# A change to a kernel

A Trainium2 kernel in Tile. Each change is traced through the code before it is run; then its result is given, and at the end why.

## The reference

~~~python
import numpy as np
import jax
import jax.numpy as jnp
def _softmax(x, axis=-1):
    return jax.nn.softmax(x, axis=axis)
def _gelu(x):
    return jax.nn.gelu(x, approximate=True)
def _silu(x):
    return jax.nn.silu(x)
def _sigmoid(x):
    return jax.nn.sigmoid(x)
def _layernorm(x, axis=-1, eps=1e-5):
    m = jnp.mean(x, axis=axis, keepdims=True)
    v = jnp.var(x, axis=axis, keepdims=True)
    return (x - m) / jnp.sqrt(v + eps)
def _scatter_add(tgt, idx, src, axis=0):
    return tgt.at[idx].add(src)
def _segment_sum(src, seg, n):
    return jax.ops.segment_sum(src, seg, n)
kernel_name = 'mk_adj_preln_d1_adj_1024_03d2e8'
def setup_inputs(seed: int = 0):
    np.random.seed(seed)
    _w = jnp.asarray
    def _rec_inputs():
        import jax
        import jax.numpy as jnp
        _gk = jax.random.key(seed)
        x = 7.22e-05 + 1 * jax.random.normal(jax.random.fold_in(_gk, 1), (3327, 1024), jnp.float32)
        _a = jax.random.bernoulli(jax.random.fold_in(_gk, 2), 0.00240457, (3327, 3327))
        _a = jnp.logical_or(_a, jnp.swapaxes(_a, -1, -2))
        _a = jnp.logical_or(_a, jnp.eye(3327, dtype=bool))
        adj = _a.astype(jnp.int32)
        return x, adj
    x, adj = _rec_inputs()
    def _L0_gnn_setup():
        import jax, jax.numpy as jnp
        import numpy as np
        N, D, O = (8192, 1024, 1024)
        key = jax.random.key(seed)
        ks = jax.random.split(key, 6)
        s = 1.0 / np.sqrt(D)
        x = jax.random.normal(ks[0], (N, D), dtype=jnp.float32)
        adj = jax.random.randint(ks[1], (N, N), 0, 2, dtype=jnp.int32)
        Wf = jax.random.normal(ks[2], (D, D), dtype=jnp.float32) * s
        Wg = jax.random.normal(ks[3], (D, D), dtype=jnp.float32) * s
        W = jax.random.normal(ks[4], (D, O), dtype=jnp.float32) * s
        bf = jnp.zeros((D,), dtype=jnp.float32)
        bg = jnp.zeros((D,), dtype=jnp.float32)
        bW = jnp.zeros((O,), dtype=jnp.float32)
        return {'x': x, 'adj': adj, 'Wf': Wf, 'bf': bf, 'Wg': Wg, 'bg': bg, 'W': W, 'bW': bW}
    _L0_gnn_all = _L0_gnn_setup()
    _L0_gnn_in = {k: v for k, v in _L0_gnn_all.items() if k in ('Wf', 'bf', 'Wg', 'bg', 'W', 'bW', )}
    del _L0_gnn_all
    return {
        "x": x,
        "adj": adj,
        "L0_gnn_Wf": _L0_gnn_in["Wf"],
        "L0_gnn_bf": _L0_gnn_in["bf"],
        "L0_gnn_Wg": _L0_gnn_in["Wg"],
        "L0_gnn_bg": _L0_gnn_in["bg"],
        "L0_gnn_W": _L0_gnn_in["W"],
        "L0_gnn_bW": _L0_gnn_in["bW"],
    }
def reference(x, adj, L0_gnn_Wf, L0_gnn_bf, L0_gnn_Wg, L0_gnn_bg, L0_gnn_W, L0_gnn_bW):
    import jax
    import jax.numpy as jnp
    def _L0_gnn_ref(x, adj, Wf, bf, Wg, bg, W, bW):
        import jax, jax.numpy as jnp
        import numpy as np
        N, D, O = (8192, 1024, 1024)
        NEG = jnp.float32(-9000000000000000.0)
        f = x @ Wf + bf
        g = x @ Wg + bg
        e = jax.nn.relu(f @ g.T)
        scores = jnp.where(adj > 0, e, NEG)
        attention = jax.nn.softmax(scores, axis=1)
        x_W = x @ W + bW
        return attention @ x_W
    h = jnp.maximum(_layernorm(x, axis=-1), 0.0)
    x = x + _L0_gnn_ref(h, adj, L0_gnn_Wf, L0_gnn_bf, L0_gnn_Wg, L0_gnn_bg, L0_gnn_W, L0_gnn_bW)
    return x
~~~

## The kernel

This version passes the check below. Parts that the changes do not touch are left out, as marked.

~~~python
from contextlib import ExitStack, contextmanager
import concourse.bass as bass
import concourse.tile as tile
from concourse import mybir
from concourse.masks import make_identity, make_lower_triangular, make_upper_triangular
from concourse._compat import with_exitstack
FP = mybir.dt.float32
I32 = mybir.dt.int32
AF = mybir.ActivationFunctionType
ALU = mybir.AluOpType
AX = mybir.AxisListType
PSUM = bass.MemoryType.PSUM
# ... lines 13 to 15 left out
EPS = 1e-5
BF = mybir.dt.bfloat16
SEG = 16
KM = 40
KL = 24
MORE = 2
NBIN = 48
CAPS = [37, 25, 23, 22, 21, 21, 20, 20, 19, 19, 18, 18, 17, 17, 17, 16, 16, 15, 15, 15, 14, 14, 13, 13, 12, 11]
ORDER = [24, 15, *range(15), *range(16, 24), 25]
# ... lines 25 to 28 left out
LAG = 2
# ... lines 30 to 42 left out
):
    nc = tc.nc
    N, D = x.shape
    O = W.shape[1]
    P = 128
    CB = 512
    KD = D // P
    NT = (N + P - 1) // P
    NB = (N + CB - 1) // CB
    TPB = CB // P
    OH = O // CB
# ... lines 54 to 58 left out
    const = ctx.enter_context(tc.tile_pool(name="const", bufs=1))
    big = ctx.enter_context(tc.tile_pool(name="big", bufs=1))
    dram = ctx.enter_context(tc.tile_pool(name="dram", bufs=1, space=DRAM))
    ident = const.tile([P, P], FP, name="ident")
    make_identity(nc, ident)
    eps = const.tile([P, 1], FP, name="eps")
# ... lines 65 to 70 left out
    with tc.tile_pool(name="weights", bufs=2) as wpool:
# ... lines 72 to 76 left out
        with tc.tile_pool(name="ln", bufs=3) as ln, tc.tile_pool(name="lnc", bufs=1) as lnc, tc.tile_pool(
            name="p_tr", bufs=3, space=PSUM
        ) as p_tr, tc.tile_pool(name="p_xw", bufs=4, space=PSUM) as p_xw:
            bW_sb = lnc.tile([P, O], FP, name="bW_sb")
            def normed_T(t):
                n = rows(t)
                xt = ln.tile([P, D], FP, name="xt")
                nc.sync.dma_start(xt[:n], x[t * P : t * P + n, :])
                st = ln.tile([P, D // CB, 6], FP, name="st")
# ... lines 86 to 121 left out
            W_sb = load_weight(W, "W_sb")
# ... lines 123 to 131 left out
        with tc.tile_pool(name="stage", bufs=2) as stage, tc.tile_pool(
# ... lines 133 to 165 left out
    small = ctx.enter_context(tc.tile_pool(name="small", bufs=4))
    p_s = ctx.enter_context(tc.tile_pool(name="p_s", bufs=2, space=PSUM))
    p_t = ctx.enter_context(tc.tile_pool(name="p_t", bufs=2, space=PSUM))
    p_o = ctx.enter_context(tc.tile_pool(name="p_o", bufs=1, space=PSUM))
# ... lines 170 to 256 left out
def edge_path(ctx: ExitStack, tc: tile.TileContext, x, adj, Wf, bf, Wg, bg, W, bW, out, flag):
    nc = tc.nc
    N, D = x.shape
    O = W.shape[1]
    P = 128
    CB = 512
    KD = D // P
    QB = 342
    QW = 3 * QB
    NT = (N + P - 1) // P
    OH = O // CB
    SW = -(-N // SEG)
    PW = KL + 1
# ... lines 270 to 275 left out
    const = ctx.enter_context(tc.tile_pool(name="const", bufs=1))
    wts = ctx.enter_context(tc.tile_pool(name="wts", bufs=1))
    wgpool = ctx.enter_context(tc.tile_pool(name="wg", bufs=1))
    dram = ctx.enter_context(tc.tile_pool(name="dram", bufs=1, space=DRAM))
    hd = dram.tile([N, D], FP, name="hd")
    pd = dram.tile([N, PW], I32, name="pd")
    cd = dram.tile([N, SEG * 8], FP, name="cd")
    ident = const.tile([P, P], FP, name="ident")
    make_identity(nc, ident)
    iotak = const.tile([P, KM], FP, name="iotak")
    nc.gpsimd.iota(iotak, pattern=[[1, KM]], base=0, channel_multiplier=0, allow_small_or_imprecise_dtypes=True)
    bads = const.tile([P, 3], FP, name="bads")
    nc.gpsimd.memset(bads, 0.0)
    perm = const.tile([P, NT], I32, name="perm")
    final = const.tile([P, 1], I32, name="final")
    A_sb = wts.tile([P, KD, QW], FP, name="A_sb")
    vb = wts.tile([P, QW], FP, name="vb")
    qpool = ctx.enter_context(tc.tile_pool(name="q", bufs=2))
    def gather(to, table, idx, **kw):
        return nc.gpsimd.indirect_dma_start(
            out=to,
            out_offset=None,
            in_=table,
            in_offset=bass.IndirectOffsetOnAxis(ap=idx, axis=0),
            **kw,
        )
    with ExitStack() as part1:
        pool1 = lambda name, bufs, **kw: part1.enter_context(tc.tile_pool(name=name, bufs=bufs, **kw))
        ln = pool1("ln", 6)
        wT = pool1("wT", 2)
        c1 = pool1("c1", 1)
        lnj = pool1("lnj", 1)
        cpool = pool1("cand", 2)
        candp = pool1("candp", 4)
        kpool = pool1("key", 5)
        p_tr = pool1("p_tr", 2, space=PSUM)
        p_mm = pool1("p_mm", 4, space=PSUM)
        p_c = pool1("p_c", 1, space=PSUM)
        HW = SEG // 2 * SW
# ... lines 315 to 329 stand in the diff
        bgT = c1.tile([P, KD], FP, name="bgT")
        rs, xs, stats, cands = {}, {}, {}, {}
        def load_adj(t, parts=((0, N),)):
            n = rows(t)
            r = rs[t] = kpool.tile([P, N], FP, name="r")
            for c0, c1_ in parts:
                for b, m in pieces(t):
                    nc.sync.dma_start(r.bitcast(I32)[b : b + m, c0:c1_], adj[t * P + b : t * P + b + m, c0:c1_])
        def load_x(t):
            xt = xs[t] = ln.tile([P, D], FP, name="xt")
            for b, m in pieces(t):
                nc.sync.dma_start(xt[b : b + m], x[t * P + b : t * P + b + m, :])
        def load_w(w, c):
            nc.sync.dma_start(A_sb[:, c, :D], w[c * P : (c + 1) * P, :])
        def degrees(t, parts=((0, N),)):
            n, r = rows(t), rs[t]
            a = r.bitcast(I32)
            for i, (b, e) in enumerate(parts):
                to = deg[:n, t : t + 1] if not i else half[:n]
                nc.scalar.activation(r[:n, b:e], a[:n, b:e], AF.Sign, accum_out=to)
                if i:
                    nc.scalar.activation(deg[:n, t : t + 1], deg[:n, t : t + 1], AF.Identity, bias=half[:n])
        def keys(t, eng):
            n, r = rows(t), rs[t]
            for b, e in HALVES:
                eng.tensor_mul(r[:n, b:e], r[:n, b:e], iotaj[:n, b:e])
        def measured(t, on_vector):
            n, xt = rows(t), xs[t]
            stats[t] = ln.tile([P, 1], FP, name="nmr"), ln.tile([P, 1], FP, name="rstd")
            if on_vector:
                st = lnj.tile([P, D // CB, 6], FP, name="st")
                for c in range(D // CB):
                    nc.vector.bn_stats(st[:n, c, :], xt[:n, c * CB : (c + 1) * CB])
                xs[t, 0] = mv = ln.tile([P, 2], FP, name="mv")
                nc.vector.bn_aggr(mv[:n], st[:n])
        def rooted(t):
            n, xt = rows(t), xs[t]
            nmr, rstd = stats[t]
            if (t, 0) in xs:
                mv = xs[t, 0]
                nc.scalar.activation(nmr[:n], mv[:n, 0:1], AF.Copy, scale=-1.0)
                nc.scalar.activation(rstd[:n], mv[:n, 1:2], AF.Sqrt, bias=eps[:n])
            else:
                sums = lnj.tile([P, 2], FP, name="sums")
                j = lnj.tile([P, D], BF, name="lnj")
                nc.scalar.activation(j[:n], xt[:n], AF.Copy, accum_out=sums[:n, 0:1])
                nc.scalar.activation(nmr[:n], sums[:n, 0:1], AF.Copy, scale=-1.0 / D)
                j = lnj.tile([P, D], BF, name="lnj")
                nc.scalar.activation(j[:n], xt[:n], AF.Square, bias=nmr[:n], accum_out=sums[:n, 1:2])
                nc.scalar.activation(rstd[:n], sums[:n, 1:2], AF.Sqrt, bias=eps[:n], scale=1.0 / D)
        def inverted(t):
            rstd = stats[t][1]
            nc.vector.reciprocal(rstd[: rows(t)], rstd[: rows(t)])
        def scaled(t):
            n, xt = rows(t), xs[t]
            nmr, rstd = stats[t]
            nc.scalar.activation(nmr[:n], nmr[:n], AF.Copy, scale=rstd[:n])
            nc.scalar.activation(xt[:n], xt[:n], AF.Relu, bias=nmr[:n], scale=rstd[:n])
        def store_h(t):
            for b, m in pieces(t):
                nc.sync.dma_start(hd[t * P + b : t * P + b + m, :], xs[t][b : b + m])
        def store_left(t):
            for b, m in pieces(t):
                nc.sync.dma_start(cd[t * P + b : t * P + b + m, :], cands[t][b : b + m])
        def store_lists(t0, t1):
            full = min(t1, N // P)
            if full > t0:
                nc.sync.dma_start(
                    pd[t0 * P : full * P, :].rearrange("(t p) k -> p t k", p=P), pay[:, t0:full, :]
                )
            if t1 > full:
                for b, m in pieces(full):
                    nc.sync.dma_start(pd[full * P + b : full * P + b + m, :], pay[b : b + m, full, :])
        def segments(t, s0, s1):
            n, r = rows(t), rs[t]
            if not s0:
                cands[t] = candp.tile([P, SEG * 8], FP, name="cand")
            for s in range(s0, s1):
                nc.vector.max(cands[t][:n, s * 8 : s * 8 + 8], r[:n, s * SW : min(N, (s + 1) * SW)])
        def listed(t):
            n, cand = rows(t), cands[t]
            u = t % BATCH if t < NT - 2 else 0
            lst = held[:, NBIN + u * KL : NBIN + (u + 1) * KL]
            nc.vector.tensor_scalar(
                pos[:n], cand[:n], 0.0, None, op0=ALU.is_gt, op1=ALU.add, accum_out=cnt[:n, t : t + 1]
            )
            for i in range(0, KL, 8):
                nc.vector.max(lst[:n, i : i + 8], cand[:n])
                if i + 8 < KL:
                    nc.vector.match_replace(cand[:n], lst[:n, i : i + 8], cand[:n], 0.0)
            if t >= NT - 2 or u == BATCH - 1:
                nc.vector.tensor_scalar(
                    pay[:n, t - u : t + 1, :KL],
                    held[:n, NBIN : NBIN + (u + 1) * KL].rearrange("p (t k) -> p t k", k=KL),
                    1.0, -1.0, op0=ALU.max, op1=ALU.add,
                )
        def one_hot(t0, t1):
            n = rows(t0)
            nc.vector.tensor_tensor(
                oh[:n, t0:t1, :],
                iotad[:n, None, :].to_broadcast([n, t1 - t0, NBIN]),
                deg[:n, t0:t1, None].to_broadcast([n, t1 - t0, NBIN]),
                op=ALU.is_equal,
            )
        def before(t):
            nc.tensor.matmul(pre, tri, oh[:, t, :], start=(t == 0), stop=False, skip_group_check=True)
        def after(t):
            nc.tensor.matmul(pre, low, oh[:, t, :], start=False, stop=(t == NT - 1), skip_group_check=True)
        def placed(t):
            n = rows(t)
            hit = cpool.tile([P, NBIN], FP, name="hit")
            nc.vector.scalar_tensor_tensor(
                hit[:n], pre[:n], 1.0, oh[:n, t, :], op0=ALU.mult, op1=ALU.mult, accum_out=rp[:n, t : t + 1]
            )
        emptied1 = []
        def empty():
            while emptied1:
                emptied1.pop(0)()
        def transposed(to, wr):
            for g in range(0, KD, 4):
                ps = p_tr.tile([P, 4, P], FP, name="ps_tr")
                for k in range(4):
                    nc.tensor.transpose(ps[:, k, :], wr[:, (g + k) * P : (g + k + 1) * P], ident)
                emptied1.append(lambda g=g, ps=ps: nc.scalar.copy(to[:, g : g + 4, :], ps))
        WfTs = {}
        def factor(c):
            WfTs[c] = wT.tile([P, KD, P], FP, name="WfT")
            transposed(WfTs[c], A_sb[:, c, :D])
        def factor_b():
            WfTs[KD] = wT.tile([P, KD, P], FP, name="WfT")
            nc.scalar.copy(WfTs[KD], bfT[:, :, None].to_broadcast([P, KD, P]))
        def product(c, o):
            ps = p_mm.tile([P, CB], FP, name="ps_A")
            for k in range(KD):
                nc.tensor.matmul(
                    ps[:, :QB], WfTs[c][:, k, :], WgT[:, k, o : o + QB], start=(k == 0), stop=(k == KD - 1)
                )
            to = A_sb[:, c, o : o + QB] if c < KD else vb[:, o : o + QB]
            emptied1.append(lambda: nc.scalar.copy(to, ps[:, :QB]))
        steps = []
        for c in [KD, *range(KD)]:
            nxt = 0 if c == KD else c + 1
            steps.append((product, c, 0))
            if nxt < KD:
                steps.append((factor, nxt))
            steps += [(product, c, QB), (product, c, 2 * QB)]
        S0, S1 = 4, 22
        plan = {i: [] for i in range(NT)}
# ... lines 478 to 491 stand in the diff
            load_adj(2)
            load_w(Wg, 2)
            load_w(Wg, 3)
            load_adj(3)
            load_adj(4)
            for c in range(4, KD):
                load_w(Wg, c)
            degrees(0, HALVES)
# ... lines 500 to 544 stand in the diff
                        empty()
# ... lines 546 to 551 stand in the diff
                for t in of(at_scale, i):
                    scaled(t)
                segments(i, SEG // 2, SEG)
                if i + 5 < NT:
                    load_adj(i + 5)
# ... lines 557 to 585 stand in the diff
                    store_lists(i - BATCH, i)
# ... lines 587 to 624 stand in the diff
            above = work[:, : NT * NBIN].rearrange("p (t d) -> p t d", d=NBIN)
            wide = work.bitcast(BF)[:, 2 * NT * NBIN :]
            ohs, place, slots = (
                wide[:, o * NT * NT : (o + w) * NT * NT] for o, w in ((0, 1), (1, 2), (3, 1))
            )
            ohs = ohs.rearrange("p (t s) -> p t s", s=NT)
            place = place.rearrange("p (t a s) -> p t a s", a=2, s=NT)
            slots = slots.rearrange("p (t s) -> p t s", s=NT)
            ohp = kpool.tile([P, N], FP, name="r").bitcast(BF)[:, : NT * P].rearrange("p (t d) -> p t d", d=P)
            incl = c1.tile([P, NBIN], FP, name="incl")
# ... lines 635 to 640 stand in the diff
            nc.vector.tensor_add(ranki, rank, rp)
            lo = c1.tile([P, NT], I32, name="lo")
# ... lines 643 to 654 stand in the diff
            nc.vector.tensor_tensor(
# ... lines 656 to 699 stand in the diff
            segments(last, 0, SEG)
            listed(last)
            store_lists(last, NT)
            store_left(last)
            over = c1.tile([P, 1], FP, name="over")
            nc.vector.tensor_scalar(over, part, float(rows(NT - 1)), float(N), op0=ALU.is_ge, op1=ALU.mult)
            nc.vector.tensor_tensor(final, perm[:, NT - 1 : NT], over, op=ALU.add)
            ne = c1.tile([P, NT], FP, name="ne")
            nc.vector.tensor_tensor(ne, deg, cnt, op=ALU.not_equal)
            nc.vector.tensor_reduce(bads[:, 0:1], ne, AX.X, ALU.max)
            nc.vector.tensor_scalar(ne, deg, 1.0, None, op0=ALU.is_lt)
            nc.vector.tensor_reduce(bads[:, 1:2], ne, AX.X, ALU.max)
            nc.vector.tensor_tensor(slots, ohs, caps[:, None, :].to_broadcast([P, NT, NT]), op=ALU.mult)
            has = c1.tile([P, NT], FP, name="has")
            nc.vector.tensor_reduce(has, slots, AX.X, ALU.add)
            nc.vector.scalar_tensor_tensor(ne, has, 1.0, deg, op0=ALU.max, op1=ALU.is_lt)
            nc.vector.tensor_reduce(bads[:, 2:3], ne, AX.X, ALU.max)
    bWb = ctx.enter_context(tc.tile_pool(name="bW", bufs=1, reuse_waits="tile")).tile([P, O], FP, name="bWb")
    nc.sync.dma_start(bWb, bW[None, :].to_broadcast([P, O]))
    psp = ctx.enter_context(tc.tile_pool(name="ps", bufs=3, reuse_waits="tile"))
    gpool = ctx.enter_context(tc.tile_pool(name="G", bufs=26, reuse_waits="tile"))
    mpool = ctx.enter_context(tc.tile_pool(name="more", bufs=1, reuse_waits="tile"))
    hTpool = ctx.enter_context(tc.tile_pool(name="hT", bufs=1, reuse_waits="tile"))
# ... lines 723 to 725 left out
    small = ctx.enter_context(tc.tile_pool(name="small", bufs=2, reuse_waits="tile"))
    p_q = ctx.enter_context(tc.tile_pool(name="p_q", bufs=2, space=PSUM, reuse_waits="tile"))
    p_t = ctx.enter_context(tc.tile_pool(name="p_t", bufs=2, space=PSUM, reuse_waits="tile"))
    p_y = ctx.enter_context(tc.tile_pool(name="p_y", bufs=1, space=PSUM, reuse_waits="tile"))
    p_o = ctx.enter_context(tc.tile_pool(name="p_o", bufs=2, space=PSUM, reuse_waits="tile"))
    def transposed2(to, of):
        for g in range(0, KD, 4):
            ps = p_t.tile([P, 4, P], FP, name="ps_t")
            for k in range(4):
                ins = nc.tensor.transpose(ps[:, k, :], of[:, (g + k) * P : (g + k + 1) * P], ident)
            copied = nc.scalar.copy(to[:, g : g + 4, :], ps)
        return copied, ins
    st = {}
    queue = {}
    @contextmanager
    def in_line():
        with ExitStack() as both:
            for ins in queue.values():
                both.enter_context(tc.issue_after(ins.ins))
            yield
    banks = {}
    def filled(pool, name, row, w, at, fresh=False):
        ps = pool.tile([P, CB], FP, name=name)
        if fresh:
            nc.tensor.matmul(ps, ident, A_sb[:, 0, :CB], start=True, stop=True)
        o = at * w % row.shape[1]
        banks[name, at] = ps
        return nc.scalar.copy(ps[:, :w], row[:, o : o + w])
# ... lines 754 to 760 stand in the diff
        fetch_list(s)
        fetch_rows(s)
    def fetch_list(s):
        pi = st[s]["pi"] = psp.tile([P, PW], I32, name="pi")
        gather(pi, pd[:, :], perm[:, s : s + 1])
    def fetch_rows(s):
        hp = st.setdefault(s, {})["hp"] = gpool.tile([P, D], FP, name="G")
        return gather(hp, hd[:, :], perm[:, s : s + 1])
    def prepare(s):
        e = st[s]
        pi = e["pi"]
        hT = hTpool.tile([P, KD, P], FP, name="hT")
        with in_line():
            copied, ins = transposed2(hT, e["hp"])
        if queue:
            queue["act"], queue["pe"] = copied, ins
        e["q"] = qpool.tile([P, QW], FP, name="q")
        e["ps_q"] = []
        for i, o in enumerate(range(0, QW, QB)):
            at = 3 * ORDER.index(s) + i
            ps = banks.pop(("ps_q", at))
            e["ps_q"].append(ps)
            with in_line():
                for k in range(KD):
                    ins = nc.tensor.matmul(
                        ps[:, :QB], hT[:, k, :], A_sb[:, k, o : o + QB], start=False, stop=(k == KD - 1),
                        skip_group_check=True,
                    )
            if queue:
                queue["pe"] = ins
            if not i:
                emptied(s, i)
        if not queue:
            prepared(s)
    def emptied(s, i):
        e = st[s]
        at = 3 * ORDER.index(s) + i
        with in_line():
            ins = nc.scalar.copy(e["q"][:, i * QB : (i + 1) * QB], e["ps_q"][i][:, :QB])
            if at + 2 < 3 * NT:
                ins = filled(p_q, "ps_q", vb, QB, at + 2)
        if queue:
            queue["act"] = ins
    def prepared(s):
        emptied(s, 1)
        emptied(s, 2)
        listed(s)
    def listed(s):
        e = st[s]
        pi = e["pi"]
        df = pi.bitcast(FP)[:, KL : KL + 1]
        mask = e["mask"] = small.tile([P, KM], FP, name="mask")
        nc.vector.tensor_scalar(mask, iotak, df, NEG, op0=ALU.is_ge, op1=ALU.mult)
        e["sc"] = small.tile([P, KM], FP, name="sc")
        if s == NT - 1:
            e["x"] = gpool.tile([P, O], FP, name="G")
            gather(e["x"], x[:, :], perm[:, s : s + 1])
        e["edges"] = [pi[:, k : k + 1] for k in range(KL)]
        if s >= MORE:
            return
        ct = xpool.tile([P, O], FP, name="res")[:, : SEG * 8]
        with tc.issue_after(st["gathered"].ins):
            gather(ct, cd[:, :], perm[:, s : s + 1])
        found = mpool.tile([P, KM - KL + 8], FP, name="found")
        for i in range(0, KM - KL + 8, 8):
            nc.vector.max(found[:, i : i + 8], ct)
            if i < KM - KL:
                nc.vector.match_replace(ct, found[:, i : i + 8], ct, 0.0)
        more = mpool.tile([P, KM - KL], I32, name="more")
        nc.vector.tensor_scalar(more, found[:, 8:], 1.0, -1.0, op0=ALU.max, op1=ALU.add)
        e["edges"] += [more[:, k : k + 1] for k in range(KM - KL)]
    G = {}
# ... lines 833 to 839 stand in the diff
                junk, g, e["q"][:, :D], 1.0, e["q"][:, D : D + 1], op0=ALU.mult, op1=ALU.add,
                accum_out=e["sc"][:, k : k + 1],
            )
    def softmax(s, k0, k1, last):
        e = st[s]
        sc = e["sc"][:, k0:k1]
        nc.vector.scalar_tensor_tensor(sc, sc, 0.0, e["mask"][:, k0:k1], op0=ALU.max, op1=ALU.add)
        nm = small.tile([P, 1], FP, name="nm")
        nc.vector.tensor_reduce(nm, sc, AX.X, ALU.max, negate=True)
        if k0:
            nc.vector.tensor_tensor(nm, nm, e["nm"], op=ALU.min)
        l = small.tile([P, 1], FP, name="l")
        with in_line():
            nc.scalar.activation(sc, sc, AF.Exp, bias=nm, accum_out=l)
        if k0:
            al = small.tile([P, 1], FP, name="al")
            nc.scalar.activation(al, e["nm"], AF.Exp, bias=nm, scale=-1.0)
            nc.vector.scalar_tensor_tensor(l, e["l"], al, l, op0=ALU.mult, op1=ALU.add)
        if last:
            rs = small.tile([P, 1], FP, name="rs")
# ... lines 860 to 866 left out
    def on_tensor(s, k0, k1):
        m = min(max(0, CAPS[s] - (7 if s in ORDER[-2:] else 12)), k1 - k0 - 2) if s not in ORDER[:2] else (k1 - k0) // 2
        ks = range(max(k0, 1), k1)
        return [k for i, k in enumerate(ks) if (i + 1) * m // len(ks) > i * m // len(ks)]
    def sum_transposed(e, g, first, last):
        if first:
            e["yT"] = p_y.tile([P, KD, P], FP, name="yT_ps")
        for c in range(KD):
            ins = nc.tensor.matmul(
                e["yT"][:, c, :], g[:, c * P : (c + 1) * P], ident, is_transpose=True,
# ... lines 877 to 897 left out
    def project(s):
# ... lines 899 to 905 left out
        for o in range(OH):
            ps = banks.pop(("ps_o", OH * ORDER.index(s) + o))
            with in_line():
                for k in range(KD):
                    ins = nc.tensor.matmul(
# ... lines 911 to 915 left out
    def result(s):
        e = st[s]
        r = e["r"] = xpool.tile([P, O], FP, name="res")
        for o in range(OH):
# ... lines 920 to 923 left out
            at = OH * ORDER.index(s) + o + 2
            with in_line():
                ins = nc.scalar.copy(to, ps)
                if at < OH * NT:
                    ins = filled(p_o, "ps_o", bWb, CB, at)
            queue["act"] = ins
        if s < NT - 1:
            gather(r, x[:, :], perm[:, s : s + 1], compute_op=ALU.add)
    def finish(s):
        with tc.issue_after(st["gathered"].ins):
            ins = nc.gpsimd.indirect_dma_start(
                out=out[:, :],
                out_offset=bass.IndirectOffsetOnAxis(ap=perm[:, s : s + 1] if s < N // P else final, axis=0),
                in_=st[s]["r"],
# ... lines 938 to 941 left out
        tc.declare_no_dep(ins.ins, group="results", reason="other rows")
        tc.add_to_no_dep_group("results", ins.ins)
    def failed():
        worst = small.tile([P, 1], FP, name="bad")
        nc.vector.tensor_reduce(worst, bads, AX.X, ALU.max)
        onesf = small.tile([P, 1], FP, name="onesf")
        nc.vector.memset(onesf, 1.0)
        ps = p_t.tile([P, 4, P], FP, name="ps_t")[:, 0, :]
        nc.tensor.matmul(ps[0:1, 0:1], worst, onesf, start=True, stop=True)
        nc.vector.tensor_copy(flag[0:1, 0:1], ps[0:1, 0:1])
        return nc.values_load(flag[0:1, 0:1], min_val=0, max_val=1 << 20)
    units = []
    for s in ORDER:
        cap = CAPS[s]
        first = FIRST if cap - FIRST <= LARGEST else (cap + 1) // 2
        units += [(s, 0, first), (s, first, cap)] if cap > ONE_CHUNK else [(s, 0, cap)]
    done = set()
    def dots(s, ks):
        for k in ks:
# ... lines 961 to 972 stand in the diff
        at = ORDER.index(s)
        if at and last and at + 2 < NT:
# ... lines 975 to 981 stand in the diff
            s2, a, b = units[i + 1]
            dots(s2, range(a, min(b, a + AHEAD)))
        if done_with and last:
            finish(done_with.pop())
        combine(s, k0, k1, last)
        if rest:
            rest()
            rest = None
        if last:
            if at:
                result(ORDER[at - 1])
                done_with.append(ORDER[at - 1])
            if at + 2 < NT:
                prepare(ORDER[at + 2])
            def rest(s=s, at=at):
                if at + 2 < NT:
                    prepared(ORDER[at + 2])
                project(s)
            if not at or i + 1 == len(units) or units[i + 1][2] == CAPS[units[i + 1][0]]:
                rest()
                rest = None
            if at + 2 == NT - 1:
                bad = failed()
    finish(done_with.pop())
    result(ORDER[-1])
    finish(ORDER[-1])
    return bad
def kernel_body(tc: tile.TileContext, x, adj, Wf, bf, Wg, bg, W, bW, out):
    nc = tc.nc
    with tc.tile_pool(name="flag", bufs=1) as fpool:
        flag = fpool.tile([1, 1], I32, name="flag")
        bad = edge_path(tc, x, adj, Wf, bf, Wg, bg, W, bW, out, flag)
        with tc.If(bad > 0):
            dense_path(tc, x, adj, Wf, bf, Wg, bg, W, bW, out)
# ... lines 1016 to 1018 left out
def kernel(**inputs):
# ... lines 1020 to 1026 left out
    for name in _INS:
        a = _np.ascontiguousarray(inputs[name])
        arrays[f"in_{name}_dram"] = a
        args.append(nc.dram_tensor(f"in_{name}_dram", a.shape, _mybir.dt.from_np(a.dtype), kind="ExternalInput").ap())
    x = arrays["in_x_dram"]
    args.append(nc.dram_tensor("out_0_dram", x.shape, _mybir.dt.from_np(x.dtype), kind="ExternalOutput").ap())
# ... lines 1033 to 1036 left out
~~~

## The check

Each version is built for the chip and then run in the instruction-level simulator with its race detector on. The run must end, and the outputs must be finite and agree with the reference within bounds. A version can fail by a data race, a semaphore race, a deadlock, NaN or inf, wrong values, a read of memory that it has not written, or a refusal by the build. The simulator fills memory that was never written with NaN and refuses most reads of bytes that still belong to an earlier tile. Tile gives a tile its slot at its first write; tiles of one tag take their slots in the order in which the code first writes them, while other ready work may be reordered; a deadlock over slots is found when the kernel is built. The race detector takes semaphore waits and drains, with what follows from them, as order. Queue order serves between TensorE's matmuls and transposes, except in the row-tile case below; on another engine it does not order a compute instruction's write after an earlier compute instruction's read, whatever the distance. It also counts as data races, when nothing orders them, two engines on one PSUM bank and 32-partition quadrant, reads included; two matmuls from different row tiles of one tiling mode into one bank and quadrant; and two Pool instructions in which different Q7 cores both read or both write the same 16 partitions, the cores being counted from each operand's start partition. A wait on an engine's compute instruction covers its earlier compute instructions. Most reads of SBUF or PSUM bytes last written under another tensor's name are refused, padding included.

## Change 1, to the kernel above

~~~diff
--- before.py
+++ after.py
@@ -315,15 +315,9 @@
         HALVES = ((0, HW), (HW, N))
         BATCH = 4
         iotaj = c1.tile([P, N], FP, name="iotaj")
-        for b, e in HALVES:
-            nc.gpsimd.iota(
-                iotaj[:, b:e], pattern=[[1, e - b]], base=b + 1, channel_multiplier=0, allow_small_or_imprecise_dtypes=True
-            )
         eps = c1.tile([P, 1], FP, name="eps")
-        nc.gpsimd.memset(eps, EPS)
         pay = c1.tile([P, NT, PW], I32, name="pay")
         deg = pay.bitcast(FP)[:, :, KL]
-        nc.gpsimd.memset(deg, 1.0)
         half = c1.tile([P, 1], FP, name="half")
         WgT = wgpool.tile([P, KD, QW], FP, tag="wg", name="WgT")
         bfT = c1.tile([P, KD], FP, name="bfT")
@@ -478,14 +472,49 @@
         for j, step in enumerate(steps):
             plan[S0 + j * (S1 - S0) // len(steps)].append(step)
         wants = {c: i for i in plan for step in plan[i] if step[0] is factor for c in [step[1]]}
-        at_load = {t: t + 2 for t in range(20)} | {20: 21, 21: 22, 22: 22, 23: 23, 24: 23, 25: 23}
-        at_stats = {t: t + 4 for t in range(18)} | {18: 22, 19: 22, 20: 23, 21: 23}
-        at_scale = {t: t + 5 for t in range(18)} | {18: 23, 19: 23}
+        at_load = {t: t + 2 for t in range(18)} | {18: 20, 19: 21, 20: 21, 21: 22, 22: 22, 23: 22, 24: 22, 25: 22}
+        at_stats = {t: t + 4 for t in range(16)} | {16: 20, 17: 20, 18: 21, 19: 22, 20: 22}
+        at_scale = {t: t + 5 for t in range(16)} | {16: 21, 17: 21, 18: 22}
         of = lambda table, i: [t for t in range(NT) if table.get(t) == i]
         with tc.manual_schedule(engines={
             mybir.EngineType.SP, mybir.EngineType.Activation, mybir.EngineType.Pool, mybir.EngineType.DVE, mybir.EngineType.PE
         }):
             load_adj(0, HALVES)
+            iotap = c1.tile([P, P], FP, name="iotap")
+            nc.gpsimd.iota(iotap, pattern=[[1, P]], base=0, channel_multiplier=0, allow_small_or_imprecise_dtypes=True)
+            for b, e in HALVES:
+                nc.gpsimd.iota(
+                    iotaj[:, b:e], pattern=[[1, e - b]], base=b + 1, channel_multiplier=0, allow_small_or_imprecise_dtypes=True
+                )
+            held = p_c.tile([P, NBIN + BATCH * KL + SEG * 8], FP, name="held")
+            iotad, pos = held[:, :NBIN], held[:, NBIN + BATCH * KL :]
+            nc.scalar.copy(iotad, iotap[:, :NBIN])
+            nc.gpsimd.memset(deg, 1.0)
+            nc.gpsimd.memset(eps, EPS)
+            nc.gpsimd.memset(WgT[:, :, D:], 0.0)
+            nc.gpsimd.dma_start(bfT, bf.rearrange("(k p) -> p k", p=P))
+            nc.gpsimd.dma_start(bgT, bg.rearrange("(k p) -> p k", p=P))
+            cnt = c1.tile([P, NT], FP, name="cnt")
+            nc.gpsimd.memset(cnt, 1.0)
+            rp = c1.tile([P, NT], FP, name="rp")
+            nc.gpsimd.memset(rp, float(P * 2 * NT))
+            oh = c1.tile([P, NT, NBIN], BF, name="oh")
+            nc.gpsimd.memset(oh[:, NT - 1, :], 0.0)
+            pre = p_c.tile([P, NBIN], FP, name="pre")
+            tri = c1.tile([P, P], BF, name="tri")
+            make_upper_triangular(nc, tri, val=1.0, diag=False)
+            low = c1.tile([P, P], BF, name="low")
+            make_lower_triangular(nc, low, val=1.0, diag=True)
+            part = c1.tile([P, 1], FP, name="part_no")
+            nc.gpsimd.iota(
+                part, pattern=[[0, 1]], base=0, channel_multiplier=1, allow_small_or_imprecise_dtypes=True
+            )
+            onesd = c1.tile([P, NBIN], FP, name="onesd")
+            nc.gpsimd.memset(onesd, 1.0)
+            caps = c1.tile([P, NT], FP, name="caps")
+            for j, cap in enumerate(CAPS):
+                nc.gpsimd.memset(caps[:, j : j + 1], float(cap))
+            nc.gpsimd.tensor_copy(WgT[:, :, D], bgT)
             load_adj(1)
             load_w(Wg, 0)
             load_w(Wg, 1)
@@ -500,45 +529,13 @@
             keys(0, nc.vector)
             degrees(1)
             keys(1, nc.gpsimd)
-            nc.gpsimd.memset(WgT[:, :, D:], 0.0)
-            nc.gpsimd.dma_start(bfT, bf.rearrange("(k p) -> p k", p=P))
-            nc.gpsimd.dma_start(bgT, bg.rearrange("(k p) -> p k", p=P))
-            held = p_c.tile([P, NBIN + BATCH * KL + SEG * 8], FP, name="held")
-            iotad, pos = held[:, :NBIN], held[:, NBIN + BATCH * KL :]
-            iotap = c1.tile([P, P], FP, name="iotap")
-            nc.gpsimd.iota(iotap, pattern=[[1, P]], base=0, channel_multiplier=0, allow_small_or_imprecise_dtypes=True)
-            nc.scalar.copy(iotad, iotap[:, :NBIN])
-            cnt = c1.tile([P, NT], FP, name="cnt")
-            nc.gpsimd.memset(cnt, 1.0)
-            rp = c1.tile([P, NT], FP, name="rp")
-            nc.gpsimd.memset(rp, float(P * 2 * NT))
-            oh = c1.tile([P, NT, NBIN], BF, name="oh")
-            nc.gpsimd.memset(oh[:, NT - 1, :], 0.0)
-            pre = p_c.tile([P, NBIN], FP, name="pre")
             for c in range(2):
                 transposed(WgT[:, :, c * P : (c + 1) * P], A_sb[:, c, :D])
                 empty()
             counted = 0
-            for i in range(NT - 2):
+            for i in range(NT - 3):
                 degrees(i + 2)
                 keys(i + 2, nc.gpsimd)
-                if i == 0:
-                    tri = c1.tile([P, P], BF, name="tri")
-                    make_upper_triangular(nc, tri, val=1.0, diag=False)
-                    low = c1.tile([P, P], BF, name="low")
-                    make_lower_triangular(nc, low, val=1.0, diag=True)
-                if i == 1:
-                    part = c1.tile([P, 1], FP, name="part_no")
-                    nc.gpsimd.iota(
-                        part, pattern=[[0, 1]], base=0, channel_multiplier=1, allow_small_or_imprecise_dtypes=True
-                    )
-                    onesd = c1.tile([P, NBIN], FP, name="onesd")
-                    nc.gpsimd.memset(onesd, 1.0)
-                    nc.gpsimd.tensor_copy(WgT[:, :, D], bgT)
-                if i == 2:
-                    caps = c1.tile([P, NT], FP, name="caps")
-                    for j, cap in enumerate(CAPS):
-                        nc.gpsimd.memset(caps[:, j : j + 1], float(cap))
                 if i < 3:
                     for c in (2 * i + 2, 2 * i + 3):
                         transposed(WgT[:, :, c * P : (c + 1) * P], A_sb[:, c, :D])
@@ -546,6 +543,12 @@
                 if i == 3:
                     factor_b()
                 empty()
+                if i % BATCH == BATCH - 2:
+                    one_hot(i - 2, i + 2)
+                if i > LAG:
+                    if counted:
+                        after(counted - 1)
+                    before(counted)
                 segments(i, 0, SEG // 2)
                 for t in of(at_scale, i):
                     inverted(t)
@@ -557,29 +560,21 @@
                 for c in range(KD):
                     if wants[c] - 2 == i:
                         load_w(Wf, c)
-                if i % BATCH == BATCH - 2:
-                    one_hot(i + 2 - BATCH, i + 2) if i < BATCH else one_hot(i - 2, i + 2)
                 for t in of(at_stats, i):
                     measured(t, t % 2)
                 for t in of(at_stats, i):
                     rooted(t)
-                if i > LAG:
-                    if counted:
-                        after(counted - 1)
-                    before(counted)
                 for step in plan[i]:
                     step[0](*step[1:])
                 listed(i)
-                if i > LAG:
-                    placed(counted)
-                    counted += 1
-                    for t in range(counted, min(NT - 2, counted + max(0, i - (NT - 6)))):
+                for t in range(counted, counted + (1 if i < NT - 5 else 2) if i > LAG else 0):
+                    if t > counted:
                         after(t - 1)
                         before(t)
-                        placed(t)
-                        counted = t + 1
+                    placed(t)
+                counted = t + 1 if i > LAG else 0
                 for t in of(at_load, i):
-                    load_x(t) if t < NT - 2 else None
+                    load_x(t) if t < NT - 3 else None
                 if i:
                     store_left(i - 1)
                 if i % BATCH == 0 and i:
@@ -587,38 +582,40 @@
                 for t in of(at_scale, i):
                     store_h(t)
                 for t in of(at_load, i):
-                    load_x(t) if t >= NT - 2 else None
-            assert counted == NT - 2, counted
+                    load_x(t) if t >= NT - 3 else None
             late, last = NT - 2, NT - 1
+            degrees(last)
+            keys(last, nc.gpsimd)
             empty()
-            for t in (NT - 6, NT - 5):
+            one_hot(late, last)
+            one_hot(last, NT)
+            for t in (NT - 7, NT - 6):
                 inverted(t)
                 scaled(t)
-            store_left(NT - 3)
-            store_lists(NT - 2 - BATCH, NT - 2)
+            store_left(NT - 4)
+            store_h(NT - 7)
             store_h(NT - 6)
-            store_h(NT - 5)
-            one_hot(late, last)
-            one_hot(last, NT)
-            after(NT - 3)
-            before(late)
-            segments(late, 0, 4)
-            measured(NT - 3, True)
-            placed(late)
-            after(late)
-            before(last)
-            segments(late, 4, 8)
-            placed(last)
-            after(last)
+            measured(NT - 5, True)
+            rooted(NT - 5)
             measured(NT - 4, False)
             rooted(NT - 4)
+            s = 0
+            after(counted - 1)
+            for t in range(counted, NT):
+                before(t)
+                segments(NT - 3, s, s + 2)
+                s += 2
+                placed(t)
+                after(t)
+                if t == NT - 3:
+                    for u in (NT - 5, NT - 4):
+                        inverted(u)
+                    for u in (NT - 5, NT - 4):
+                        scaled(u)
+                        store_h(u)
+            segments(NT - 3, s, s + 1)
+            measured(NT - 3, True)
             rooted(NT - 3)
-            inverted(NT - 4)
-            inverted(NT - 3)
-            scaled(NT - 4)
-            scaled(NT - 3)
-            store_h(NT - 4)
-            store_h(NT - 3)
             measured(late, False)
             rooted(late)
             work = kpool.tile([P, N], FP, name="r")
@@ -635,6 +632,9 @@
             nc.vector.tensor_tensor_scan(incl, onesd, pre, 0.0, op0=ALU.mult, op1=ALU.add)
             nc.vector.tensor_scalar(incl, incl, -1.0, float(N), op0=ALU.mult, op1=ALU.add)
             nc.vector.tensor_mul(above, oh, incl[:, None, :].to_broadcast([P, NT, NBIN]))
+            inverted(NT - 3)
+            scaled(NT - 3)
+            store_h(NT - 3)
             rank = c1.tile([P, NT], FP, name="rank")
             nc.vector.tensor_reduce(rank, above, AX.X, ALU.add)
             ranki = c1.tile([P, NT], I32, name="ranki")
@@ -643,12 +643,17 @@
             nc.vector.tensor_scalar(lo, ranki, P - 1, None, op0=ALU.bitwise_and)
             hi = c1.tile([P, NT], I32, name="hi")
             nc.vector.tensor_scalar(hi, ranki, 7, None, op0=ALU.logical_shift_right)
+            inverted(late)
+            scaled(late)
+            store_h(late)
+            measured(last, True)
+            rooted(last)
             nc.vector.tensor_tensor(
                 ohp, lo[:, :, None].to_broadcast([P, NT, P]), iotap[:, None, :].to_broadcast([P, NT, P]), op=ALU.is_equal
             )
-            inverted(late)
-            scaled(late)
-            store_h(late)
+            inverted(last)
+            scaled(last)
+            store_h(last)
             nc.vector.tensor_tensor(
                 ohs, hi[:, :, None].to_broadcast([P, NT, NT]), iotap[:, None, :NT].to_broadcast([P, NT, NT]), op=ALU.is_equal
             )
@@ -656,44 +661,54 @@
                 place[:, :, 0, :], ohs, iotap[:, :NT, None].to_broadcast([P, NT, NT]), op=ALU.mult
             )
             nc.vector.tensor_scalar(place[:, :, 1, :], ohs, part, None, op0=ALU.mult)
-            measured(last, False)
-            rooted(last)
             ps = p_mm.tile([P, CB], FP, name="ps_A")
             for t in range(NT):
                 nc.tensor.matmul(
                     ps[:, : 2 * NT], ohp[:, t, :], place[:, t, :, :].rearrange("p a s -> p (a s)"),
                     start=(t == 0), stop=(t == NT - 1),
                 )
-            segments(late, 8, 12)
-            inverted(last)
-            scaled(last)
-            store_h(last)
-            W_sb = wgpool.tile([P, KD, QW], FP, tag="wg", name="W_sb")[:, :, :O]
-            nc.sync.dma_start(W_sb, W.rearrange("(k p) o -> p k o", p=P))
+            segments(NT - 3, s + 1, SEG)
             tens = c1.tile([P, NT], FP, name="tens")
             nc.vector.tensor_copy(tens, ps[:, NT : 2 * NT])
             nc.vector.scalar_tensor_tensor(tens, ps[:, :NT], float(P), tens, op0=ALU.mult, op1=ALU.add)
             nc.vector.tensor_scalar(perm, tens, float(N - 1), None, op0=ALU.min)
-            s0 = ORDER[0]
-            hp0 = ln.tile([P, D], FP, name="xt")
-            gather(hp0, hd[:, :], perm[:, s0 : s0 + 1])
-            q0 = qpool.tile([P, QW], FP, name="q")
-            pq = []
-            for i in range(3):
-                pq.append(p_mm.tile([P, CB], FP, name="ps_A"))
-                nc.tensor.matmul(pq[i], ident, A_sb[:, 0, :CB], start=True, stop=True)
-                nc.scalar.copy(pq[i][:, :QB], vb[:, i * QB : (i + 1) * QB])
-            hT0 = wT.tile([P, KD, P], FP, name="WfT")
-            transposed(hT0, hp0)
-            empty()
-            for i in range(3):
+            hps = []
+            for s in ORDER[:2]:
+                hps.append(ln.tile([P, D], FP, name="xt"))
+                gather(hps[-1], hd[:, :], perm[:, s : s + 1])
+            W_sb = wgpool.tile([P, KD, QW], FP, tag="wg", name="W_sb")[:, :, :O]
+            nc.gpsimd.dma_start(W_sb, W.rearrange("(k p) o -> p k o", p=P))
+            def bank(i, fresh):
+                ps = p_mm.tile([P, CB], FP, name="ps_A")
+                if fresh:
+                    nc.tensor.matmul(ps, ident, A_sb[:, 0, :CB], start=True, stop=True)
+                nc.scalar.copy(ps[:, :QB], vb[:, i * QB : (i + 1) * QB])
+                return ps
+            def third(ps, hT, i):
                 for k in range(KD):
                     nc.tensor.matmul(
-                        pq[i][:, :QB], hT0[:, k, :], A_sb[:, k, i * QB : (i + 1) * QB], start=False, stop=(k == KD - 1),
+                        ps[:, :QB], hT[:, k, :], A_sb[:, k, i * QB : (i + 1) * QB], start=False, stop=(k == KD - 1),
                         skip_group_check=True,
                     )
-                nc.scalar.copy(q0[:, i * QB : (i + 1) * QB], pq[i][:, :QB])
-            segments(late, 12, SEG)
+            qs = [qpool.tile([P, QW], FP, name="q") for s in ORDER[:2]]
+            hTs = [wT.tile([P, KD, P], FP, name="WfT") for s in ORDER[:2]]
+            pq = [bank(i, True) for i in range(3)]
+            transposed(hTs[0], hps[0])
+            empty()
+            pq.append(bank(0, True))
+            third(pq[0], hTs[0], 0)
+            transposed(hTs[1], hps[1])
+            empty()
+            for j in range(6):
+                if j < 5:
+                    third(pq[j + 1], hTs[(j + 1) // 3], (j + 1) % 3)
+                nc.scalar.copy(qs[j // 3][:, j % 3 * QB : (j % 3 + 1) * QB], pq[j][:, :QB])
+                if j < 2:
+                    pq.append(bank(j + 1, False))
+            listed(NT - 3)
+            store_lists(NT - 2 - BATCH, NT - 2)
+            store_left(NT - 3)
+            segments(late, 0, SEG)
             listed(late)
             store_lists(late, last)
             store_left(late)
@@ -754,7 +769,7 @@
     one = small.tile([P, 1], FP, name="one")
     tc.keep_in_program_order(nc.scalar.activation(one, ident[:, :1], AF.Exp))
     for at in range(2):
-        filled(p_q, "ps_q", vb, QB, 3 + at, True)
+        filled(p_q, "ps_q", vb, QB, 6 + at, True)
         filled(p_o, "ps_o", bWb, CB, at, True)
     def fetch(s):
         st[s] = {}
@@ -833,7 +848,8 @@
     def dot(s, k, behind=None):
         e = st[s]
         g = G[s, k] = gpool.tile([P, D], FP, name="G")
-        st["gathered"] = gather(g, hd[:, :], e["edges"][k])
+        with tc.issue_after(st["gate"].ins) if s == ORDER[1] else ExitStack():
+            st["gathered"] = gather(g, hd[:, :], e["edges"][k])
         junk = jpool.tile([P, D], BF, name="junk")
         with tc.issue_after(behind.ins) if behind else ExitStack():
             nc.vector.tensor_tensor_reduce(
@@ -961,12 +977,13 @@
             if (s, k) not in done:
                 done.add((s, k))
                 dot(s, k, st[ORDER[-2]].get("summed") if s == ORDER[-1] else None)
-    e = st[ORDER[0]] = {"q": q0, "pi": psp.tile([P, PW], I32, name="pi")}
-    with tc.issue_after(fetch_rows(ORDER[1]).ins):
-        gather(e["pi"], pd[:, :], perm[:, ORDER[0] : ORDER[0] + 1])
-        fetch_list(ORDER[1])
-    listed(ORDER[0])
-    prepare(ORDER[1])
+    for j, s in enumerate(ORDER[:2]):
+        st[s] = {"q": qs[j]}
+        fetch_list(s)
+        listed(s)
+    dots(ORDER[0], range(CAPS[ORDER[0]]))
+    with tc.issue_after(st["gathered"].ins):
+        st["gate"] = nc.gpsimd.tensor_copy(small.tile([P, 1], FP, name="gate"), qs[1][:, QB : QB + 1])
     rest, done_with = None, []
     for i, (s, k0, k1) in enumerate(units):
         last = k1 == CAPS[s]
@@ -975,7 +992,7 @@
             fetch(ORDER[at + 2])
         dots(s, range(k0, k1))
         if not at:
-            with tc.issue_after(st["gathered"].ins):
+            with tc.issue_after(st["gate"].ins):
                 fetch(ORDER[2])
         softmax(s, k0, k1, last)
         if i + 1 < len(units):
~~~

### Trace

1. The hunks in order.
   - Setup: the iota and memsets of `iotaj`, `eps` and `deg` move into the `manual_schedule` block.
   - Tables: `at_load`, `at_stats` and `at_scale` change (tag `xt`, pool `ln`, 6 slots).
   - Block head: the constants (`iotap`, `held`, `cnt`, `rp`, `oh`, `tri`, `low`, `part`, `caps`, `WgT[:, :, D:]`) are written early.
   - Main loop: it runs `NT - 3` trips instead of `NT - 2`; `one_hot`/`before`/`after` move up; the counting of `placed` changes; the load split becomes `NT - 3`.
   - Tail: statistics, scaling and stores of tiles 19 to 25 are rearranged, and tile 23's segments move out of the loop.
   - Query part: two rows (`ORDER[:2]`) are gathered and projected through `p_mm`'s four banks; `W_sb` loads from Pool.
   - Second part: `filled` starts at 6, `gate` orders gathers, and `prepare(ORDER[1])` goes.

2. Constants. N = 3327 gives NT = 26. Are moved operands written before they are read? `iotap` is written before `nc.scalar.copy(iotad, ...)`; `eps` and `deg` are set by Pool before `degrees(0)` and the first `rooted`; `bgT` is loaded before `tensor_copy(WgT[:, :, D], bgT)`, which follows the memset of that column. Tile orders these by RAW and WAW, so nothing is read unwritten there.

3. Does each tile get loaded, measured and scaled once? Loads: t = 0..17 at i = 2..19, 18 at 20, 19 and 20 at 21, 21..25 at 22. Statistics: 0..15 at 4..19, 16 and 17 at 20, 18 at 21, 19 and 20 at 22, then 21..25 in the tail. Scaling: 0..15 at 5..20, 16 and 17 at 21, 18 at 22; the tail scales 19, 20 (`for t in (NT - 7, NT - 6)`), 21, 22, 23, 24, 25. Coverage is complete.

4. Do the six `xt` slots suffice for that order? `ln = pool1("ln", 6)`, and `load_x` takes `ln.tile([P, D], FP, name="xt")`. A slot frees only when `store_h(t)` has read the tile.
   - Middle trip, i = 10: it loads t = 8, needing tile 2's slot; tile 2 was scaled and stored at i = 7. Free.
   - i = 20: t = 18 needs tile 12's slot, stored at 17. i = 21: 19 and 20 need those of 13 and 14, stored at 18 and 19.
   - Last trip, i = 22: 21 and 22 need slots 15 and 16, stored at 20 and 21. `store_h(18)` follows. Then `load_x(t) if t >= NT - 3` issues 23 (slot of 17, stored at 21), 24 (slot of 18, just stored) and 25.
   - Tile 25 needs the slot of 19. At this point 19, 20, 21, 22, 23 and 24 are all live: six tiles, six slots.

5. Who frees tile 19? `scaled(NT - 7)` rewrites it and `store_h(NT - 7)` reads it out; both are written after the loop. `store_h` issues on `nc.sync`, as does `load_x`. The block is `tc.manual_schedule(engines={... SP, ...})`, whose evident purpose is to keep the written order on the named engines. In that order SP reaches `load_x(25)` at i = 22 before `store_left(NT - 4)`, `store_h(NT - 7)`.

6. The cycle: the DMA of x rows for tile 25 waits until tile 19 is released; that release needs `store_h(19)`; `store_h(19)` is on SP behind the waiting DMA. The Trainium skill's DMA page says semaphore waits happen on the issuing sequencer before dispatch, so SP's later DMAs stay behind that wait. Could another slot help? Tile 20 is also stored later (`store_h(NT - 6)`), and 21 to 24 later still, so none frees without SP moving on. Could Activation or DVE move first? They can scale 19, but only the store releases the slot.

7. Does the earlier table show the same arithmetic holding? It scaled 18 and 19 at i = 23, stored them, and only then loaded 24 and 25 (`t >= NT - 2`), so 25 found tile 19 already stored. The new `at_scale` ends at `18: 22`, one tile short for five loads at i = 22.

8. Counting of `placed`: i = 3..20 takes one each, giving 18; i = 21 and 22 take two each, giving 22; the tail takes 22..25 with `after(21)` first. `one_hot(20, 24)` at i = 22 precedes `before(20)`, and `deg` column 23 comes from `degrees(23)` at i = 21. `segments(NT - 3, ...)` covers 0..8, then 8, then 9..15. Sound.

9. `kpool` has 5 slots: `work` and `ohp` take those of tiles 21 and 22, whose segments finished in the loop; 23, 24 and 25 keep theirs. No shortage.

10. `p_mm`'s four banks: the permutation's `ps`, then `pq[0..2]`, and `pq[3]` in the bank of `ps` after `tens` has read it. `pq[4]` and `pq[5]` are not fresh, but reuse banks of `pq[0]` and `pq[1]` after their copies to `qs[0]`. The identity matmul with `start=True` set all 512 columns' bits there, later matmuls have `start=False`, and ScalarE writes leave bits alone, so accumulation onto `vb` is right. `third(pq[4])` at j = 3 follows its creation at j = 0.

11. Second part: `filled(..., 6 + at, True)` gives offset 6·342 mod 1026 = 0, matching `at = 3 * ORDER.index(s) + i` for `ORDER[2]`. `listed` for rows 24 and 15 returns at `s >= MORE`, so `st["gathered"]` is not read early. `gate` is a Pool copy SBUF to SBUF and waits only on `qs[1]`. Lines 860 to 866 and 877 to 897 are unseen; nothing above rests on them.

12. Weighing: the shortage in step 4 is fixed by counts, seven `xt` tiles live against six slots, and the only relief sits behind the waiting instruction on the same queue. It is met while the schedule is being built, before any data could be wrong. The remaining doubt is whether `manual_schedule` holds SP strictly to written order. The forecast is a deadlock over slots.

Verdict before the run: it deadlocks (chance of passing: 8 in 100).

### Result

The version deadlocked.

~~~text
DeadlockException: Deadlock detected!
Tile xt_1774 (needed by I-1775, InstDMACopy from kernel.py::335) is waiting for a slot of tag 'xt' (without tag= or offset=, a tile's tag is its name) of pool 'ln' (bufs=6); all of that tag's slots are held by xt_1700, xt_1702, xt_1764, xt_1766, xt_1770, xt_1772.
If the tiles on a line above must be live at the same time, raise bufs= for their tag or give some of them another tag.
  line 1050, in kernel: with _tile.TileContext(nc) as tc:
~~~

## Trying a fix

Steps 4 to 6 found this. `xt_1774` is tile 25; `xt_1700` and `xt_1702` are 19 and 20, and `xt_1764`, `xt_1766`, `xt_1770` and `xt_1772` are 21 to 24. The load of 25 must follow the tail's first stores; a seventh slot would cost SBUF.

~~~diff
--- before.py
+++ after.py
@@ -473,5 +473,5 @@
             plan[S0 + j * (S1 - S0) // len(steps)].append(step)
         wants = {c: i for i in plan for step in plan[i] if step[0] is factor for c in [step[1]]}
-        at_load = {t: t + 2 for t in range(18)} | {18: 20, 19: 21, 20: 21, 21: 22, 22: 22, 23: 22, 24: 22, 25: 22}
+        at_load = {t: t + 2 for t in range(18)} | {18: 20, 19: 21, 20: 21, 21: 22, 22: 22, 23: 22, 24: 22}
         at_stats = {t: t + 4 for t in range(16)} | {16: 20, 17: 20, 18: 21, 19: 22, 20: 22}
         at_scale = {t: t + 5 for t in range(16)} | {16: 21, 17: 21, 18: 22}
@@ -596,4 +596,5 @@
             store_h(NT - 7)
             store_h(NT - 6)
+            load_x(last)
             measured(NT - 5, True)
             rooted(NT - 5)
~~~

Tiles 19 to 24 fill the six slots when the loop ends. The stores of 19 and 20 then precede the load of 25 on SP and wait only for scaling that needs nothing from tile 25. `measured(last, True)` comes much later. The two gathered rows reuse the slots of 20 and 21, whose stores are already written. No space is added. The remaining risk is a second fault in the rewritten query part or in left-out lines. Chance of passing: 80 in 100.

The patched version passed the check.

The run confirms that the order now builds and that the outputs pass; the patched version was not run on a chip. The patch cures the fault and keeps four of the five loads that the change puts at i = 22: only tile 25's moves out of the loop, behind the tail's first two `store_h` calls. `load_x(last)` could stand one line earlier, right after `store_h(NT - 7)`; behind `store_h(NT - 6)` it has one store more ahead of it than the slot needs.

## Why change 1 failed

The deciding rule comes from the message and the code: a tile whose tag has all its slots held waits for a release, and under a fixed written order that release must not stand behind the waiting load on the same queue. Before the change, tiles 18 and 19 were scaled and stored at i = 23, ahead of the loads of 24 and 25, so tile 25 found a slot already given back.

On a chip. The build stops while the instructions are being ordered, so no program exists and nothing reaches a chip.

The trace in hindsight. The verdict was right, and by the real cause. Steps 4 to 6 decided it, and their slot counts recount correctly. Step 8 is off where it says `segments(NT - 3, ...)` "covers 0..8, then 8": four trips of two cover 0 to 7, then 8, then 9 to 15. Step 11's "waits only on `qs[1]`" speaks of waits; the code also places `gate` behind `st["gathered"].ins` in Pool's queue through `issue_after`. The slip in step 8 does not touch the fault. Step 5 rested on a guess, the "evident purpose" of `manual_schedule`, and step 12 kept it as a doubt; the deadlock, and the pass once the load stood behind the stores, fit SP holding the written order. No second fault was named, and none showed.

To carry over. When a change regroups loads and stores of one tag under a fixed written order, count the live tiles at each load. Where a load needs a slot that is still held, check that the release does not depend on an instruction that stands behind that load on its queue. A freeing store on the same queue must therefore be written before the load.
